# A change to a kernel

A Trainium2 kernel in raw Bass. Each change is traced through the code before it is run; then its result is given, and at the end why.

## The inputs

The reference program's inputs, by name, type and shape:

~~~text
x: float32 [32, 128, 128]
ctx_512: float32 [32, 128, 64]
g_xattn: float32 [1]
g_ffn: float32 [1]
L0_xattn_Wq: float32 [128, 1024]
L0_xattn_Wk: float32 [64, 1024]
L0_xattn_Wv: float32 [64, 1024]
L0_xattn_Wo: float32 [1024, 128]
L0_xattn_bo: float32 [128]
L0_ffn_gate_w: float32 [32, 128]
L0_ffn_gate_bias: float32 [32]
L0_ffn_expert_gate: float32 [32, 64, 128]
L0_ffn_expert_up: float32 [32, 64, 128]
L0_ffn_expert_down: float32 [32, 128, 64]
L0_ffn_shared_gate: float32 [128, 128]
L0_ffn_shared_up: float32 [128, 128]
L0_ffn_shared_down: float32 [128, 128]
~~~

## The kernel

This version passes the check below. Parts that the changes do not touch are left out, as marked.

~~~python
from contextlib import ExitStack
import concourse.bass as bass
from concourse import mybir
F32 = mybir.dt.float32
F32R = mybir.dt.float32r
BF16 = mybir.dt.bfloat16
I32 = mybir.dt.int32
ACT = mybir.ActivationFunctionType
ALU = mybir.AluOpType
AX_X = mybir.AxisListType.X
P = 128
NB = 32
D = 128
HEADS, HD, CD = 16, 64, 64
PAIRS = HEADS // 2
CB = 4
NCH = NB // CB
CT = CB * P
NE, EI = 32, 64
GROUPS, GE = 4, 8
GROUPS_TAKEN = 2
UNITS = NE // 2 + 1
FW = UNITS * P
WCOLS = 3 * FW
WSTEP = WCOLS // NB
# ... lines 26 to 34 left out
LAG = 4
SLOTS = 6
ROUTE_FROM, ROUTE_PLACES = 2 * 3 + 1, 21
HIDS = 5
UPS = 3
WBC_SLOTS = 4
WBC_GROUPS = (UNITS - 1) // 2
WEIGHTS_AT = 14
X2_AT = 15
# ... lines 44 to 50 stand in the diff
            return stack.enter_context(nc.sbuf_tensor(name, shape, dt))
        def sem(name):
            return stack.enter_context(nc.semaphore(name))
        def raw(ap):
            return ap.bitcast(F32)
        def flat(ap, n):
            return ap.rearrange({3: "p a b -> p (a b)", 4: "p a b c -> p (a b c)"}[n])
        x_sb = sb("x_sb", [P, NB, D])
        ident = sb("ident", [P, P])
# ... lines 60 to 62 left out
        tanh_g = sb("tanh_g", [P, 2])
        bo_bc = sb("bo_bc", [P, D])
        bo_gated = sb("bo_gated", [P, D])
# ... lines 66 to 71 left out
        tokens = area.rearrange("p a n -> p (a n)").rearrange("p (a n) -> p a n", n=CT)
        silu_g, hid = tokens[:, 0:2, :], tokens[:, 2:2 + HIDS, :]
        result, y_t = tokens[:, 2 + HIDS, :], tokens[:, 3 + HIDS, :]
        a_hi = sb("a_hi", [P, PAIRS, P], F32R)
        a_lo = sb("a_lo", [P, PAIRS, P], F32R)
        c_pair = sb("c_pair", [P, PAIRS, D])
# ... lines 78 to 97 left out
        hid_hi, hid_lo = (halves[:, i, 0:SLOTS * CT].rearrange("p (s n) -> p s n", s=SLOTS) for i in range(2))
# ... lines 99 to 124 left out
        bank = [stack.enter_context(nc.psum_tensor(f"bank{i}", [P, 512], F32)) for i in range(8)]
        scores_ps, st_ps, u_ps, ut_ps, small_ps = bank[0:2], bank[2:4], bank[4:6], bank[6], bank[7]
        early_ps = ((bank[6:8], bank[4:6]), (bank[0:2], bank[4:6]))
        gate_ps, up_ps, route_ps, y_ps, misc_ps = bank[0:2], bank[2:5], bank[5], bank[6], bank[7]
        x_in = [sem("x_in0"), sem("x_in1")]
        wqk_in, wvo_in, small_in, router_in = sem("wqk_in"), sem("wvo_in"), sem("small_in"), sem("router_in")
        keys_in = [sem(f"keys_in{b}") for b in range(CB)]
        raw_in = [sem(f"raw_in{b}") for b in range(CB)]
        wraw_in = [sem("wraw_in0"), sem("wraw_in1")]
        maxrow_in = [sem("maxrow_in0"), sem("maxrow_in1")]
        result_free = sem("result_free")
        zeroed, const_step, const_ready = sem("zeroed"), sem("const_step"), sem("const_ready")
        neg_zeroed, neg_ready = sem("neg_zeroed"), sem("neg_ready")
        tanh_ready, bo_ready = sem("tanh_ready"), sem("bo_ready")
        fold_done, ahi_ready, alo_ready, c_ready = (
            sem("fold_done"), sem("ahi_ready"), sem("alo_ready"), sem("c_ready"))
        ln_step, xn_ready = [sem("ln_step"), sem("ln2_step")], sem("xn_ready")
        xt_done, xhi_ready, xlo_ready = sem("xt_done"), sem("xhi_ready"), sem("xlo_ready")
        g_done, ghi_ready, glo_ready = sem("g_done"), sem("ghi_ready"), sem("glo_ready")
        ctxhi_ready, ctx_ready = sem("ctxhi_ready"), sem("ctx_ready")
        warm_ready = sem("warm_ready")
        waits_passed, loads_begun = sem("waits_passed"), sem("loads_begun")
        wsplit_hi, wsplit_ready = sem("wsplit_hi"), sem("wsplit_ready")
        smax_done, max_ready = sem("smax_done"), sem("max_ready")
        maxt_done, maxt_ready = sem("maxt_done"), sem("maxt_ready")
        st_done, exp_ready = sem("st_done"), sem("exp_ready")
        u_done, inv_ready, norm_ready = sem("u_done"), sem("inv_ready"), sem("norm_ready")
        ut_done, ut_ready = sem("ut_done"), sem("ut_ready")
        bias_added, attn_done, x2_ready = sem("bias_added"), sem("attn_done"), sem("x2_ready")
        x2t_ready, x2hi_ready, x2lo_ready = sem("x2t_ready"), sem("x2hi_ready"), sem("x2lo_ready")
        logits_done, sig_ready = sem("logits_done"), sem("sig_ready")
        route_step, weight_ready = sem("route_step"), sem("weight_ready")
        wt_done, wt_ready, rows_out = sem("wt_done"), sem("wt_ready"), sem("rows_out")
        wbc_in = [sem(f"wbc_in{slot}") for slot in range(WBC_SLOTS)]
        gate_done, up_done = sem("gate_done"), sem("up_done")
        silu_ready, gated_ready = sem("silu_ready"), sem("gated_ready")
# ... lines 161 to 166 stand in the diff
            eng.wait_ge(s, value)
        x_dram = x.rearrange("b n d -> n b d")
        out_dram = out.rearrange("b n d -> n b d")
        def pairs_of(h):
            return slice(4 * h, 4 * h + 4)
        def rows(q):
            return slice(q * HD, q * HD + HD)
        def in_chunks(eng, body):
            body(0, True, False)
            with eng.Fori(1, NCH - 1) as c:
                body(c, False, False)
            body(NCH - 1, False, True)
# ... lines 179 to 184 stand in the diff
            if u >= slots:
                return UNITS * c + u - slots + 1
            before = max(v for v in range(UNITS) if v % slots == u)
            return UNITS * c - UNITS + before + 1
        block = stack.enter_context(nc.Block())
        @block.sync
        def _(sp):
            def wait_first(s, value):
                wait(sp, s, value)
                sp.sem_inc(loads_begun, 1)
            def load_keys(b, t):
                sp.dma_start(ctx_keys[:, b, 0:CD], ctx_nat[:, bass.ds(t, 1), :].rearrange("m a d -> m (a d)"))\
                    .then_inc(keys_in[b], 16)
            def load_raw(b, tokens):
                for q in range(2):
                    sp.dma_start(ctx_raw[q * CD:q * CD + CD, b, :], ctx_t[:, bass.ds(tokens, P)])\
                        .then_inc(raw_in[b], 16)
            def load_weights(slot, cols):
                sp.dma_start(w_raw[:, slot, :], experts[:, bass.ds(cols, WSTEP)]).then_inc(wraw_in[slot], 16)
            def load_max_row(t, parity, before):
                wait_first(maxt_ready, t + 1)
                wait_first(st_done, 4 * before + 4)
                for q in range(2):
                    sp.dma_start(raw(max_rows[q * HD:q * HD + 1, parity, :, :]),
                                 raw(max_t[q * PAIRS:(q + 1) * PAIRS, parity, :])).then_inc(maxrow_in[parity], 16)
            def load_diag(diag, w, q, arrived):
                sp.dma_start(diag[rows(q), :, q * CD:q * CD + CD],
                             w.rearrange("(p q r) n -> q r p n", q=2, r=HD)[q]).then_inc(arrived, 16)
            sp.dma_start(x_sb[:, 0:CB, :], x_dram[:, 0:CB, :]).then_inc(x_in[0], 16)
            sp.dma_start(wq_pair, wq_t.rearrange("(p r) n -> r p n", r=P)).then_inc(wqk_in, 16)
            sp.wait_ge(zeroed, 2)
# ... lines 216 to 220 left out
            sp.dma_start(wo_pair, wo.rearrange("(p r) n -> r p n", r=P)).then_inc(wvo_in, 16)
# ... lines 222 to 225 left out
            sp.dma_start(bo_bc[:], bo.rearrange("(a n) -> a n", a=1).broadcast_to([P, D])).then_inc(small_in, 16)
# ... lines 227 to 232 left out
            sp.dma_start(router_w[:], router_t).then_inc(router_in, 16)
            sp.dma_start(x_sb[:, CB:NB, :], x_dram[:, CB:NB, :]).then_inc(x_in[1], 16)
            for slot in range(2):
                load_weights(slot, slot * WSTEP)
            sp.wait_ge(const_ready, 1)
# ... lines 238 to 252 left out
            in_chunks(sp, attention)
            def store_rows(c):
                wait_first(wt_ready, c + 1)
                sp.dma_start(rows_dram[bass.ds(c, 1), :, :].rearrange("a e n -> (a e) n"), weight_rows[:])\
                    .then_inc(rows_out, 16)
            def load_group(c, g):
                if g == 0:
                    wait_first(rows_out, 16 * c + 16)
                if g >= WBC_SLOTS:
                    wait_first(hid_ready, UNITS * c + 2 * (g - WBC_SLOTS) + 3)
                elif not isinstance(c, int) or c > 0:
                    wait_first(hid_ready, UNITS * (c - 1) + 2 * (g + WBC_GROUPS - WBC_SLOTS) + 3)
                for i in range(2):
                    picked = rows_dram[bass.ds(c, 1), 4 * g + i:4 * g + i + 3:2, :].broadcast_to([EI, 2, CT])
                    sp.dma_start(wbc[i * EI:(i + 1) * EI, g % WBC_SLOTS, :, :], picked)\
                        .then_inc(wbc_in[g % WBC_SLOTS], 16)
            def store_result(c):
                wait_first(result_ready, c + 1)
                sp.dma_start(out_dram[:, bass.ds(c * CB, CB), :], result.rearrange("p (b d) -> p b d", b=CB))\
                    .then_inc(result_free, 16)
            def experts_of(c, first, last):
                for g in range(WBC_SLOTS, WBC_GROUPS):
                    if g == WBC_GROUPS - 1 and not first:
                        store_result(c - 1)
# ... lines 277 to 280 left out
                        load_group(c + 1, g)
            sp.sem_inc(result_free, 16)
            store_rows(0)
            for g in range(WBC_SLOTS):
# ... lines 285 to 292 stand in the diff
            nc.gpsimd.memset(wv_diag, 0.0).then_inc(zeroed, 1)
            nc.gpsimd.memset(ones_col[:], 1.0).then_inc(const_step, 1)
            nc.gpsimd.memset(ident[:], 0.0).then_inc(const_step, 1)
            nc.gpsimd.memset(raw(max_rows[:]), 0.0).then_inc(const_ready, 1)
# ... lines 297 to 300 left out
            nc.gpsimd.affine_select(out=ident[:], in_=ident[:], compare_op=ALU.not_equal, fill=1.0, base=0,
                                    pattern=[[-1, P]], channel_multiplier=1).then_inc(const_ready, 1)
            def split_context(b, t, c):
# ... lines 304 to 306 left out
                nc.gpsimd.tensor_tensor(ctx_hi[:, b, :], ctx_raw[:, b, :], ones_col[:].broadcast_to([P, P]), ALU.mult)\
                    .then_inc(ctxhi_ready, 1)
                pool.wait_ge(ctxhi_ready, t + 1)
                nc.gpsimd.tensor_tensor(ctx_lo[:, b, :], ctx_raw[:, b, :], raw(ctx_hi[:, b, :]), ALU.subtract)\
                    .then_inc(ctx_ready, 1)
            def split_weights(slot, t, nth, contexts):
                cols = bass.ds(t * WSTEP, WSTEP)
                pool.wait_ge(wraw_in[slot], 16 * nth + 16)
                pool.wait_ge(ctx_ready, contexts)
                nc.gpsimd.tensor_tensor(w_hi[:, cols], w_raw[:, slot, :], ones_col[:].broadcast_to([P, WSTEP]),
                                        ALU.mult).then_inc(wsplit_hi, 1)
                pool.wait_ge(wsplit_hi, t + 1)
                nc.gpsimd.tensor_tensor(w_lo[:, cols], w_raw[:, slot, :], raw(w_hi[:, cols]), ALU.subtract)\
                    .then_inc(wsplit_ready, 1)
            def add_bias(t, c):
                pool.wait_ge(xn_ready, CB * (c + 1))
                tile = x_sb[:, bass.ds(t, 1), :].rearrange("p a d -> p (a d)")
                nc.gpsimd.tensor_tensor(tile, tile, bo_gated[:], ALU.add).then_inc(bias_added, 1)
# ... lines 325 to 328 left out
            def attention(c, first, last):
                for b in range(CB):
                    t = CB * c + b
                    split_weights(b % 2, t, 2 * c + b // 2, NB if last else t + CB)
# ... lines 333 to 336 left out
            pool.wait_ge(x_in[1], 16)
            in_chunks(pool, attention)
            def x2t_low(c, parity):
                pool.wait_ge(x2hi_ready, c + 1)
# ... lines 341 to 347 stand in the diff
                    nc.gpsimd.tensor_tensor(hid_lo[:, u % SLOTS, :], hid[:, u % HIDS, :], raw(hid_hi[:, u % SLOTS, :]),
                                            ALU.subtract).then_inc(hidlo_ready, 1)
                    if u == 4 and not last:
                        x2t_low(c + 1, 1 - parity)
# ... lines 352 to 354 left out
        def _(act):
            def xt_high(i):
                act.wait_ge(xt_done, i + 1)
                wait(act, g_done, 8 * i)
                nc.scalar.activation(xnt_hi[:], ut_ps[:], ACT.Copy).then_inc(xhi_ready, 1)
            def g_high(g, ring, banks=range(4)):
                for j in banks:
                    act.wait_ge(g_done, 4 * g + j + 1)
                    wait(act, st_done, 8 * g - 8)
                    nc.scalar.activation(g_hi[:, ring, 2 * j:2 * j + 2, :],
                                         bank[j][:].rearrange("p (h n) -> p h n", h=2), ACT.Copy)\
                        .then_inc(ghi_ready, 1)
            def max_out(t, parity, loads_before):
                act.wait_ge(maxt_done, t + 1)
                wait(act, maxrow_in[parity], 32 * loads_before)
                nc.scalar.activation(max_t[:, parity, :], small_ps[0:HEADS, 0:P], ACT.Copy).then_inc(maxt_ready, 1)
            def ut_out(t, parity, r):
                act.wait_ge(ut_done, 2 * t + r + 1)
                wait(act, attn_done, t - 1)
                nc.scalar.activation(u_t[:, parity, 4 * r:4 * r + 4, :],
                                     ut_ps[:].rearrange("p (h n) -> p h n", h=4), ACT.Copy).then_inc(ut_ready, 1)
            def x2t_out(c, ps=misc_ps):
                act.wait_ge(xt_done, NCH + c + 1)
                wait(act, x2lo_ready, c)
                nc.scalar.activation(x2t[:], ps[:], ACT.Copy).then_inc(x2t_ready, 1)
            def x2t_high(c, parity):
                act.wait_ge(x2t_ready, c + 1)
                wait(act, up_done, UNITS * (c - 1))
                nc.scalar.activation(x2t_hi[:, parity, :], x2t[:], ACT.Copy).then_inc(x2hi_ready, 1)
            def sigmoid_high(c, ps=route_ps):
                act.wait_ge(logits_done, c + 1)
                nc.scalar.activation(ps[:, 3 * CB * NE:4 * CB * NE], ps[:, 0:CB * NE], ACT.Tanh, scale=0.5).then_inc(sig_ready, 1)
            def sigmoid_low(c, ps=route_ps):
                act.wait_ge(route_step, ROUTE_STEPS * c + 1)
                nc.scalar.activation(silu_low[:], ps[:, CB * NE:2 * CB * NE], ACT.Silu).then_inc(sig_ready, 1)
            for i in range(2):
                act.wait_ge(fold_done, i + 1)
                half = slice(4 * i, 4 * i + 4)
# ... lines 393 to 396 left out
            nc.scalar.activation(tanh_g[:], gates[:], ACT.Tanh).then_inc(tanh_ready, 1)
            act.wait_ge(tanh_ready, 1)
            nc.scalar.activation(bo_gated[:], bo_bc[:], ACT.Copy, scale=tanh_g[:, 0:1]).then_inc(bo_ready, 1)
            g_high(0, 0)
            for i in range(2):
                act.wait_ge(fold_done, i + 3)
                nc.scalar.activation(c_pair[:, 4 * i:4 * i + 4, :], u_ps[i][:].rearrange("p (h n) -> p h n", h=4),
                                     ACT.Copy, scale=tanh_g[:, 0:1]).then_inc(c_ready, 1)
# ... lines 405 to 413 left out
            def attention(c, first, last):
                for b in range(CB):
# ... lines 416 to 420 left out
                    if not (first and b == 0):
                        ut_out(t - 1, (b - 1) % 2, 0)
                    if b == 1:
                        if last:
                            x2t_out(0, ut_ps)
                        else:
                            xt_high(c + 1)
                    if last and b == 2:
# ... lines 429 to 439 stand in the diff
                act.wait_ge(wt_done, c + 1)
# ... lines 441 to 456 stand in the diff
                    if u == 2:
                        act.wait_ge(hid_ready, UNITS * c + 1)
                    else:
                        wait(act, gated_ready, (UNITS - 1) * c + (u - 2 if u > 0 else 0))
                    nc.scalar.activation(silu_g[:, u % 2, :], gate_ps[u % 2][:], ACT.Silu).then_inc(silu_ready, 1)
                    if u >= 2:
# ... lines 463 to 468 stand in the diff
                        x2t_out(c + 1)
                    if routed_at(c, u, 1):
                        x2t_high(c + 1, 1 - parity)
                    if routed_at(c, u, 2):
                        sigmoid_high(c + 1)
                    if routed_at(c, u, 3):
                        sigmoid_low(c + 1)
                    if u == WEIGHTS_AT + 1 and not last:
                        weights_out(c + 1)
# ... lines 478 to 484 stand in the diff
                dve.wait_ge(s, value)
                dve.sem_inc(waits_passed, 1)
            def ln_level(which, n, t, level):
                base, stepped = LN_STEPS * n, ln_step[which]
                v, w = var_eps[:, which, :], half_var[:, which, :]
                i, newton_op = divmod(level - 5, 3)
                if level == 0:
                    for b in range(CB):
                        nc.vector.bn_stats(bn6[:, which, b, :],
                                           x_sb[:, bass.ds(t + b, 1), :].rearrange("p a d -> p (a d)"))\
                            .then_inc(stepped, 1)
                elif level == 1:
# ... lines 497 to 499 left out
                elif level == 2:
                    dve.wait_ge(stepped, base + 2 * CB)
                    nc.vector.tensor_scalar(v, mean_var[:, which, :, 1], EPS, None, ALU.add).then_inc(stepped, 1)
                    nc.vector.tensor_scalar(w, mean_var[:, which, :, 1], EPS, -0.5, ALU.add, ALU.mult)\
                        .then_inc(stepped, 1)
                elif level == 3:
# ... lines 506 to 508 left out
                    nc.vector.tensor_copy(mean2[:, bass.ds(t, CB)] if which else mean1[:], mean_var[:, which, :, 0])\
                        .then_inc(stepped, 1)
                elif level == 4:
                    dve.wait_ge(stepped, base + 2 * CB + 4)
                    nc.vector.tensor_scalar(guess[:, which, 0, :], rsqrt_bits[:, which, :], GUESS_SCALE, None, ALU.mult)\
                        .then_inc(stepped, 1)
                else:
                    r, better = guess[:, which, i, :], guess[:, which, (i + 1) % NEWTON_STEPS, :]
                    if i == NEWTON_STEPS - 1:
                        better = rstd2[:, bass.ds(t, CB)] if which else rstd[:]
                    square, product = newton[:, which, 0, :], newton[:, which, 1, :]
                    dve.wait_ge(stepped, base + 2 * CB + 5 + 3 * i + newton_op)
                    if newton_op == 0:
                        ins = nc.vector.tensor_tensor(square, r, r, ALU.mult)
                    elif newton_op == 1:
                        ins = nc.vector.tensor_tensor(product, square, w, ALU.mult)
                    else:
                        ins = nc.vector.scalar_tensor_tensor(better, product, 1.5, r, ALU.add, ALU.mult)
                    ins.then_inc(stepped, 1)
            def ln_apply(n, t):
                dve.wait_ge(ln_step[0], LN_STEPS * (n + 1))
                wait(dve, xt_done, n)
                for b in range(CB):
                    nc.vector.tensor_scalar(xn[:, b, :], x_sb[:, bass.ds(t + b, 1), :].rearrange("p a d -> p (a d)"),
                                            mean1[:, b:b + 1], rstd[:, b:b + 1], ALU.subtract, ALU.mult)\
                        .then_inc(xn_ready, 1)
            def ln2_apply(n, t):
                dve.wait_ge(ln_step[1], LN_STEPS * (n + 1))
                wait(dve, xt_done, NCH + n)
                for b in range(CB):
                    nc.vector.tensor_scalar(xn[:, b, :], x_sb[:, bass.ds(t + b, 1), :].rearrange("p a d -> p (a d)"),
                                            mean2[:, bass.ds(t + b, 1)], rstd2[:, bass.ds(t + b, 1)],
                                            ALU.subtract, ALU.mult).then_inc(xn_ready, 1)
            def xt_low(i):
                dve.wait_ge(xhi_ready, i + 1)
                nc.vector.tensor_tensor(xnt_lo[:], ut_ps[:], raw(xnt_hi[:]), ALU.subtract).then_inc(xlo_ready, 1)
            def g_low(g, ring, banks=range(4)):
                for j in banks:
                    dve.wait_ge(ghi_ready, 4 * g + j + 1)
                    nc.vector.tensor_tensor(g_lo[:, ring, 2 * j:2 * j + 2, :],
                                            bank[j][:].rearrange("p (h n) -> p h n", h=2),
                                            raw(g_hi[:, ring, 2 * j:2 * j + 2, :]), ALU.subtract)\
                        .then_inc(glo_ready, 1)
            def take_max(t, parity, h, q, ps=scores_ps):
                dve.wait_ge(smax_done, 4 * t + 2 * h + q + 1)
                wait(dve, maxt_done, t - 1)
                first = q * PAIRS + 4 * h
                nc.vector.tensor_reduce(row_max[:, parity, first:first + 4],
                                        ps[q][:].rearrange("p (h m) -> p h m", h=4), AX_X, ALU.max)\
                    .then_inc(max_ready, 1)
            def normalise(t, parity, h, q):
                k = 2 * h + q
                u = u_ps[q][:, 0:4 * (CD + 1)].rearrange("p (h d) -> p h d", h=4)
                dve.wait_ge(u_done, 4 * t + k + 1)
                wait(dve, inv_ready, 4 * t + k - 3)
                nc.vector.reciprocal(inv_sum[:, k, :], u[:, :, CD]).then_inc(inv_ready, 1)
                dve.wait_ge(inv_ready, 4 * t + k + 1)
                wait(dve, ut_done, 2 * (t - 2) + h + 1)
# ... lines 567 to 577 stand in the diff
            def so_far(c, alone=False):
                (wait_first if alone else dve.wait_ge)(route_step, ROUTE_STEPS * c + counted[0])
            counted = [0]
            routed = [route_ps]
# ... lines 582 to 591 left out
            def logits_below(c, ps=route_ps):
                counted[0], routed[0] = 0, ps
                dve.wait_ge(sig_ready, 2 * c + 1)
                step(nc.vector.tensor_scalar(quarter(1), quarter(0), -1.0, None, ALU.min))
            def sigmoid_high(c):
                dve.wait_ge(sig_ready, 2 * c + 2)
                step(nc.vector.reciprocal(quarter(1), quarter(1)))
                step(nc.vector.tensor_scalar(risen[:], quarter(3), 0.5, 0.5, ALU.mult, ALU.add))
            def sigmoid_low(c):
                so_far(c)
                step(nc.vector.tensor_tensor(quarter(1), silu_low[:], quarter(1), ALU.mult))
            def sigmoid_rise(c):
                so_far(c)
                step(nc.vector.tensor_tensor(risen[:], risen[:], quarter(1), ALU.subtract))
            def sigmoid_risen(c):
                so_far(c)
                step(nc.vector.scalar_tensor_tensor(risen[:], quarter(0), -1.0, risen[:], ALU.is_gt, ALU.mult))
# ... lines 609 to 638 left out
            def mask_experts(c):
                so_far(c)
                step(nc.vector.tensor_tensor(
                    flat(masked[:], 3).rearrange("p (b e) -> p b e", e=GE),
                    quarter(3).rearrange("p (b e) -> p b e", e=GE),
                    flat(group_mask[:], 3).unsqueeze(2).broadcast_to([P, CB * GROUPS, GE]), ALU.mult))
# ... lines 645 to 652 left out
            def picked_scores(c):
                so_far(c)
                step(nc.vector.scalar_tensor_tensor(quarter(0), flat(expert_left[:], 3), PICKED,
                                                    quarter(2), ALU.is_equal, ALU.mult))
            def picked_sum(c):
                so_far(c)
                step(nc.vector.tensor_reduce(weight_sum(0), by_tile(quarter(0)), AX_X, ALU.add))
            def picked_guard(c):
                so_far(c)
                step(nc.vector.tensor_scalar(weight_sum(1), weight_sum(0), 1e-20, None, ALU.add))
# ... lines 663 to 665 left out
            def weights_of(c):
# ... lines 667 to 669 left out
                nc.vector.scalar_tensor_tensor(weight[:], by_tile(quarter(0)), ROUTED_SCALING,
                                               weight_inv[:].unsqueeze(2).broadcast_to([P, CB, NE]),
                                               ALU.mult, ALU.mult).then_inc(weight_ready, 1)
            route_levels = (
# ... lines 674 to 679 stand in the diff
            for q in range(2):
                nc.vector.memset(raw(neg_ones[q * HD:q * HD + 1, :]), -1.0).then_inc(neg_ready, 1)
            dve.wait_ge(x_in[0], 16)
            for level in range(LN_LEVELS):
                ln_level(0, 0, 0, level)
            ln_apply(0, 0)
            for i in range(2):
                dve.wait_ge(ahi_ready, i + 1)
                half = slice(4 * i, 4 * i + 4)
                nc.vector.scalar_tensor_tensor(a_lo[:, half, :], scores_ps[i][:].rearrange("p (h n) -> p h n", h=4), SCALE,
                                               raw(a_hi[:, half, :]), ALU.mult, ALU.subtract).then_inc(alo_ready, 1)
# ... lines 691 to 702 left out
            def attention(c, first, last):
                for b in range(CB):
                    t = CB * c + b
                    for h in range(2):
                        step_of_chunk = 2 * b + h
# ... lines 708 to 710 left out
                        if h == 1 and not (first and b < 2):
                            residual(t - 2)
                        if not last:
                            for level in LN_AT.get(step_of_chunk, ()):
                                ln_level(0, c + 1, t - b + CB, level)
                            if step_of_chunk == 2:
                                ln_apply(c + 1, t - b + CB)
                        if not first:
                            for level in LN2_AT.get(step_of_chunk, ()):
                                ln_level(1, c - 1, t - b - CB, level)
# ... lines 721 to 729 stand in the diff
                                    g_low(2 * c + 2 + b // 2, b // 2)
                                normalise(t, b % 2, 0, q)
                            elif not (first and b == 0):
                                normalise(t - 1, (b - 1) % 2, 1, q)
                        if step_of_chunk == 2 and not last:
# ... lines 735 to 745 stand in the diff
                if routed_at(c, u, 2) and place == 1:
                    route_levels[0](c + 1)
                at, places, levels = 2 * (u - (c == 0)) + place - ROUTE_FROM, ROUTE_PLACES, len(route_levels) - 1
# ... lines 749 to 760 stand in the diff
                dve.wait_ge(silu_ready, n + 1)
                dve.wait_ge(up_done, n + 1)
                if u == 0:
                    wait(dve, hidlo_ready, free_of(HIDS, c, u))
                    nc.vector.tensor_tensor(hid[:, u % HIDS, :], silu_g[:, u % 2, :], up_ps[u % UPS][:], ALU.mult)\
                        .then_inc(hid_ready, 1)
                else:
                    nc.vector.tensor_tensor(up_ps[u % UPS][:], silu_g[:, u % 2, :], up_ps[u % UPS][:], ALU.mult)\
                        .then_inc(gated_ready, 1)
            def weigh_hidden(c, u):
                dve.wait_ge(gated_ready, (UNITS - 1) * c + u)
                wait(dve, hidlo_ready, free_of(HIDS, c, u))
                group, i = divmod(u - 1, 2)
                dve.wait_ge(wbc_in[group % WBC_SLOTS], 32 * (WBC_GROUPS // WBC_SLOTS * c + group // WBC_SLOTS + 1))
                nc.vector.tensor_tensor(hid[:, u % HIDS, :], up_ps[u % UPS][:], wbc[:, group % WBC_SLOTS, i, :],
                                        ALU.mult).then_inc(hid_ready, 1)
# ... lines 777 to 785 stand in the diff
                    if u > 1:
                        weigh_hidden(c, u - 1)
                    levels_at(c, parity, u, 1, first, last)
                    if u == X2_AT and c + 2 < NCH:
                        ln2_apply(c + 2, CB * (c + 2))
                    if u == 6 and not first:
# ... lines 792 to 798 stand in the diff
                (wh, wl), (xh, xl) = w, x
                nc.tensor.matmul(ps, wh, xh, start=start, stop=False)
                nc.tensor.matmul(ps, wl, xh, start=False, stop=False)
                return nc.tensor.matmul(ps, wh, xl, start=False, stop=stop)
            def transpose_norm(n, ps):
                pe.wait_ge(xn_ready, CB * n + CB)
                for i in range(CB):
                    ins = nc.tensor.transpose(ps[:, i * P:(i + 1) * P], xn[:, i, :], ident[:])
                ins.then_inc(xt_done, 1)
            def g_project(ring, chunk, bank_free):
                pe.wait_ge(xlo_ready, chunk + 1)
                for j in range(4):
# ... lines 811 to 814 left out
                    for i in range(2):
                        p = 2 * j + i
                        cols = slice(ring * 2 * P, (ring + 1) * 2 * P)
                        ins = split_product(bank[j][:, i * 2 * P:(i + 1) * 2 * P],
                                            (a_hi[:, p, :], a_lo[:, p, :]), (xnt_hi[:, cols], xnt_lo[:, cols]))
                    ins.then_inc(g_done, 1)
            def max_scores(t, b, nth, h, ps=scores_ps):
                pe.wait_ge(ghi_ready, 4 * nth + 2 * h + 2)
                if ps is scores_ps:
# ... lines 824 to 827 left out
                cols = slice((b % 2) * P, (b % 2 + 1) * P)
                for i in range(4):
                    for q in range(2):
                        ins = nc.tensor.matmul(ps[q][:, i * P:(i + 1) * P],
                                               g_hi[rows(q), (b // 2) % 2, 4 * h + i, cols], ctx_hi[rows(q), b % CB, :],
                                               start=True, stop=True)
                        if i == 3:
                            ins.then_inc(smax_done, 1)
            def transpose_max(t, parity):
                pe.wait_ge(max_ready, 4 * t + 4)
                wait(pe, x2_ready, t - 3)
                wait(pe, maxt_ready, t)
                nc.tensor.transpose(small_ps[0:HEADS, 0:P], row_max[:, parity, :], ident[:]).then_inc(maxt_done, 1)
            def scores(t, b, nth, h, loads, projections):
                if h == 0:
                    pe.wait_ge(maxrow_in[b % 2], 32 * loads)
                    pe.wait_ge(glo_ready, 4 * (nth if projections is None else projections - 1) + 4)
                wait(pe, exp_ready, 4 * t + 2 * h)
                cols = slice((b % 2) * P, (b % 2 + 1) * P)
# ... lines 847 to 849 left out
                for q in range(2):
                    nc.tensor.matmul(st_ps[q][:], ctx_lo[rows(q), b, :], g_hi[rows(q), b // 2, pairs_of(h), cols],
                                     start=False, stop=False)
                for q in range(2):
                    nc.tensor.matmul(st_ps[q][:], ctx_hi[rows(q), b, :], g_lo[rows(q), b // 2, pairs_of(h), cols],
# ... lines 855 to 858 left out
            def weigh(t, b, h, q, loads):
# ... lines 860 to 864 left out
                for i in range(4):
                    ins = nc.tensor.matmul(u_ps[q][:, i * (CD + 1):(i + 1) * (CD + 1)],
                                           probs_t[:, k, i, :], ctx_keys[:, b, :], start=True, stop=True)
                ins.then_inc(u_done, 1)
            def transpose_u(t, parity, r):
                pe.wait_ge(norm_ready, 4 * t + 2 * r + 2)
                wait(pe, ut_ready, 2 * t + r)
                for i in range(4):
                    ins = nc.tensor.transpose(ut_ps[:, i * P:(i + 1) * P],
                                              u_norm[:, parity, 4 * r + i, :, :].rearrange("p q d -> p (q d)"), ident[:])
                ins.then_inc(ut_done, 1)
            def route(c, ps):
                pe.wait_ge(x2t_ready, c + 1)
                for i in range(CB):
                    ins = nc.tensor.matmul(ps[:, i * NE:(i + 1) * NE], x2t[:, i * P:(i + 1) * P], router_w[:],
                                           start=True, stop=True)
                ins.then_inc(logits_done, 1)
            def transpose_weights(c, ps):
                pe.wait_ge(weight_ready, c + 1)
# ... lines 884 to 893 stand in the diff
            def fold(left, right, banks):
                for i in range(2):
                    for j in range(4):
                        p = 4 * i + j
                        ins = nc.tensor.matmul(banks[i][:, j * P:(j + 1) * P], left[:, p, :], right[:, p, :],
                                               start=True, stop=True)
                    ins.then_inc(fold_done, 1)
            def keep_busy(products, ps=small_ps):
                for _ in range(products):
                    nc.tensor.matmul(ps[:], c_pair[:, 0, :], c_pair[:, 0:4, :], start=True, stop=True)
# ... lines 904 to 912 left out
            fold(wv_diag, wo_pair, u_ps)
# ... lines 914 to 923 left out
            def attention(c, first, last):
                for b in range(CB):
# ... lines 926 to 946 left out
                    if last and b == CB - 1:
                        pe.wait_ge(x2_ready, t - 2)
                    if not (first and b < 2):
                        project_out(t - 2, b % 2, t + 1 if last and b == CB - 1 else t + 2)
# ... lines 951 to 963 left out
                    weigh(t, b, 0, 1, c + 1)
            pe.wait_ge(neg_ready, 2)
            in_chunks(pe, attention)
            transpose_u(NB - 1, (NB - 1) % 2, 0)
# ... lines 968 to 994 stand in the diff
                    if u == 0:
# ... lines 996 to 1017 stand in the diff
                            pe.wait_ge(wt_ready, c + 1)
                        else:
                            pe.wait_ge(x2t_ready, c + 2)
                        transpose_y(c - 1)
                    if u == WEIGHTS_AT and not last:
                        if first:
                            pe.wait_ge(x2t_ready, 2)
# ... lines 1025 to 1038 stand in the diff
    import numpy as np
    import concourse.bacc as bacc
    from concourse.bass_utils import run_bass_kernel_spmd
    lay = np.ascontiguousarray
    ctx = np.asarray(ctx_512)
    def up(w, shared):
        return np.concatenate([np.asarray(shared).T, np.asarray(w).reshape(NE * EI, D).T], axis=1)
    down = np.concatenate([np.asarray(L0_ffn_shared_down).T,
                           np.asarray(L0_ffn_expert_down).transpose(0, 2, 1).reshape(NE * EI, D)], axis=0)
    down = down.reshape(UNITS, P, D).transpose(1, 0, 2).reshape(P, FW)
    experts = np.concatenate([up(L0_ffn_expert_gate, L0_ffn_shared_gate), up(L0_ffn_expert_up, L0_ffn_shared_up), down],
                             axis=1)
    arrays = {
        "x": lay(x), "ctx_nat": lay(ctx.transpose(1, 0, 2)), "ctx_t": lay(ctx.reshape(NB * P, CD).T),
# ... lines 1053 to 1058 left out
    ins = [nc.dram_tensor(n, a.shape, F32, kind="ExternalInput").ap() for n, a in arrays.items()]
    out = nc.dram_tensor("out", (NB, P, D), F32, kind="ExternalOutput").ap()
    build(nc, *ins, out)
    r = run_bass_kernel_spmd(nc, [arrays], core_ids=[0])
    return r.results[0]["out"]
~~~

## The check

Each version is built for the chip and then run in the instruction-level simulator with its race detector on. The run must end, and the outputs must be finite and agree with the reference within bounds. A version can fail by a data race, a semaphore race, a deadlock, NaN or inf, wrong values, a read of memory that it has not written, or a refusal by the build. The simulator fills memory that was never written with NaN and refuses most reads of bytes that still belong to an earlier tile. The race detector takes semaphore waits and drains, with what follows from them, as order. Queue order serves between TensorE's matmuls and transposes, except in the row-tile case below; on another engine it does not order a compute instruction's write after an earlier compute instruction's read, whatever the distance. It also counts as data races, when nothing orders them, two engines on one PSUM bank and 32-partition quadrant, reads included; two matmuls from different row tiles of one tiling mode into one bank and quadrant; and two Pool instructions in which different Q7 cores both read or both write the same 16 partitions, the cores being counted from each operand's start partition. A wait on an engine's compute instruction covers its earlier compute instructions. Most reads of SBUF or PSUM bytes last written under another tensor's name are refused, padding included.

## Change 1, to the kernel above

~~~diff
--- before.py
+++ after.py
@@ -44,7 +44,7 @@
 LN_LEVELS = 5 + 3 * NEWTON_STEPS
 LN_AT = {0: range(0, 9), 1: range(9, 12), 2: range(12, LN_LEVELS)}
 LN2_AT = {4: range(0, 6), 5: range(6, 9), 6: range(9, LN_LEVELS)}
-ROUTE_LEVELS = 13
+SEAM = (1, 7, 11, 15, 18, 21)
 def build(nc, x, ctx_nat, ctx_t, g_xattn, g_ffn, wq_t, wk_t, wv_t, wo, bo, router_t, router_bias, experts, out):
     with ExitStack() as stack:
         def sb(name, shape, dt=F32):
@@ -161,6 +161,7 @@
         hid_ready, hidhi_ready, hidlo_ready = sem("hid_ready"), sem("hidhi_ready"), sem("hidlo_ready")
         down_done, yt_ready = sem("down_done"), sem("yt_ready")
         y_done, result_ready = sem("y_done"), sem("result_ready")
+        last_lo_ready, halves_out = sem("last_lo_ready"), [sem("half_out0"), sem("half_out1")]
         def wait(eng, s, value):
             if isinstance(value, int) and value <= 0:
                 return
@@ -179,6 +180,8 @@
         def in_all_chunks(body):
             for c in range(NCH):
                 body(c, c % 2, c == 0, c == NCH - 1)
+        def halved(half):
+            return slice(half * CT // 2, (half + 1) * CT // 2)
         def routed_at(c, u, offset):
             return c + 1 < NCH and u == offset + (c == 0)
         def free_of(slots, c, u):
@@ -285,8 +288,14 @@
                 load_group(0, g)
             for c in range(NCH):
                 experts_of(c, c == 0, c == NCH - 1)
-            store_result(NCH - 1)
-            sp.wait_ge(result_free, 16 * NCH + 16)
+            for i in range(2):
+                wait_first(result_ready, NCH + i)
+                b = CB * (NCH - 1) + i * CB // 2
+                sp.dma_start(out_dram[:, b:b + CB // 2, :],
+                             result[:, halved(i)].rearrange("p (b d) -> p b d", b=CB // 2)).then_inc(halves_out[i], 16)
+            sp.wait_ge(result_free, 16 * NCH)
+            for i in range(2):
+                sp.wait_ge(halves_out[i], 16)
         @block.gpsimd
         def _(pool):
             nc.gpsimd.memset(wk_diag, 0.0).then_inc(zeroed, 1)
@@ -341,7 +350,7 @@
                 nc.gpsimd.tensor_tensor(x2t_lo[:, parity, :], x2t[:], raw(x2t_hi[:, parity, :]), ALU.subtract)\
                     .then_inc(x2lo_ready, 1)
             def experts_low(c, parity, first, last):
-                for u in range(UNITS):
+                for u in range(UNITS - 1 if last else UNITS):
                     n = UNITS * c + u
                     pool.wait_ge(hidhi_ready, n + 1)
                     wait(pool, down_done, free_of(SLOTS, c, u))
@@ -429,11 +438,11 @@
                         x2t_high(0, 0)
                     exp_of(t, 1, 0)
                     exp_of(t, 1, 1)
+                    if not (first and b == 0):
+                        ut_out(t - 1, (b - 1) % 2, 1)
                     if last and b == 2:
                         sigmoid_high(0, scores_ps[1])
                         sigmoid_low(0, scores_ps[1])
-                    if not (first and b == 0):
-                        ut_out(t - 1, (b - 1) % 2, 1)
                     if b % 2 == 1 and not last:
                         g_high(2 * c + 2 + b // 2, b // 2)
             def weights_out(c, ps=misc_ps):
@@ -441,16 +450,15 @@
                 wait(act, rows_out, 16 * c)
                 nc.scalar.activation(weight_rows[:], ps[0:NE, :], ACT.Copy).then_inc(wt_ready, 1)
             in_chunks(act, attention)
-            ut_out(NB - 1, (NB - 1) % 2, 0)
-            weights_out(0, up_ps[1])
-            ut_out(NB - 1, (NB - 1) % 2, 1)
+            for r in range(2):
+                ut_out(NB - 1, (NB - 1) % 2, r)
             def hidden_high(c, u):
                 act.wait_ge(hid_ready, UNITS * c + u + 1)
                 wait(act, down_done, free_of(SLOTS, c, u))
                 nc.scalar.activation(hid_hi[:, u % SLOTS, :], hid[:, u % HIDS, :], ACT.Copy).then_inc(hidhi_ready, 1)
-            def y_out(c):
+            def y_out(c, cols=slice(0, CT)):
                 act.wait_ge(down_done, UNITS * (c + 1))
-                nc.scalar.activation(y_t, y_ps[:], ACT.Copy).then_inc(yt_ready, 1)
+                nc.scalar.activation(y_t[:, cols], y_ps[:, cols], ACT.Copy).then_inc(yt_ready, 1)
             def experts_of(c, parity, first, last):
                 for u in range(UNITS):
                     act.wait_ge(gate_done, UNITS * c + u + 1)
@@ -463,6 +471,8 @@
                         hidden_high(c, u - 2)
                     elif not first:
                         hidden_high(c - 1, UNITS - 2 + u)
+                    if u == 0 and first:
+                        weights_out(0, y_ps)
                     if u == LAG - 1 and not first:
                         y_out(c - 1)
                     if routed_at(c, u, 0):
@@ -478,7 +488,8 @@
             in_all_chunks(experts_of)
             for u in (UNITS - 2, UNITS - 1):
                 hidden_high(NCH - 1, u)
-            y_out(NCH - 1)
+            for i in range(2):
+                y_out(NCH - 1, halved(i))
         @block.vector
         def _(dve):
             def wait_first(s, value):
@@ -567,11 +578,11 @@
                 nc.vector.tensor_tensor(u_norm[:, parity, pairs_of(h), q, :], u[:, :, 0:CD],
                                         inv_sum[:, k, :].unsqueeze(2).broadcast_to([P, 4, CD]), ALU.mult)\
                     .then_inc(norm_ready, 1)
-            def residual(t):
+            def residual(t, projected=small_ps[:, D:2 * D]):
                 dve.wait_ge(bias_added, t + 1)
                 dve.wait_ge(attn_done, t + 1)
                 tile = x_sb[:, bass.ds(t, 1), :].rearrange("p a d -> p (a d)")
-                nc.vector.tensor_tensor(tile, small_ps[:, D:2 * D], tile, ALU.add).then_inc(x2_ready, 1)
+                nc.vector.tensor_tensor(tile, projected, tile, ALU.add).then_inc(x2_ready, 1)
             def step(ins):
                 ins.then_inc(route_step, 1)
                 counted[0] += 1
@@ -674,6 +685,9 @@
                 logits_below, sigmoid_high, sigmoid_low, sigmoid_rise, sigmoid_risen, scores_of, choices,
                 best_in_groups, group_scores, best_groups, take_groups, mark_groups, mask_groups, mask_experts,
                 best_experts, mark_experts, picked_scores, picked_sum, picked_guard, picked_inverse, weights_of)
+            def route_chunk_0(a, b):
+                for level in route_levels[a:b]:
+                    level(0)
             nc.vector.memset(c_pair[:, 0:4, :], 0.0).then_inc(warm_ready, 1)
             nc.vector.memset(raw(neg_ones[:]), 0.0).then_inc(neg_zeroed, 1)
             dve.wait_ge(neg_zeroed, 1)
@@ -721,9 +735,10 @@
                         if last:
                             if step_of_chunk == 1:
                                 ln2_apply(0, 0)
-                            if b == CB - 1:
-                                for level in route_levels[1 + ROUTE_LEVELS * h:1 + ROUTE_LEVELS * (h + 1)]:
-                                    level(0)
+                            if step_of_chunk == 6:
+                                route_chunk_0(SEAM[0], SEAM[1])
+                            if step_of_chunk == 7:
+                                route_chunk_0(SEAM[1], SEAM[2])
                         for q in range(2):
                             if h == 1:
                                 if q == 1 and b % 2 == 1 and not last:
@@ -735,11 +750,16 @@
                             xt_low(c + 1)
                         if step_of_chunk == 5 and last:
                             route_levels[0](0, scores_ps[1])
+                        if step_of_chunk == 7 and last:
+                            route_chunk_0(SEAM[2], SEAM[3])
             in_chunks(dve, attention)
             for q in range(2):
                 normalise(NB - 1, (NB - 1) % 2, 1, q)
+            route_chunk_0(SEAM[3], SEAM[4])
             residual(NB - 2)
-            residual(NB - 1)
+            route_chunk_0(SEAM[4], SEAM[5])
+            ln2_apply(1, CB)
+            residual(NB - 1, u_ps[0][:, 0:D])
             def levels_at(c, parity, u, place, first, last):
                 if first and place == 1 and 1 <= u <= LN_LEVELS:
                     ln_level(1, NCH - 1, NB - CB, u - 1)
@@ -749,12 +769,15 @@
                 if not last and 0 <= at < places:
                     for level in route_levels[1 + at * levels // places:1 + (at + 1) * levels // places]:
                         level(c + 1)
-            def result_of(c):
-                dve.wait_ge(y_done, c + 1)
+            def result_of(c, half=None):
+                cols, batches = slice(0, CT), slice(CB * c, CB * c + CB)
+                if half is not None:
+                    cols, batches = halved(half), slice(CB * c + half * CB // 2, CB * c + (half + 1) * CB // 2)
+                dve.wait_ge(y_done, c + 1 + (half or 0))
                 dve.wait_ge(result_free, 16 * c + 16)
                 nc.vector.scalar_tensor_tensor(
-                    result, misc_ps[:], tanh_g[:, 1:2],
-                    x_sb[:, bass.ds(CB * c, CB), :].rearrange("p b d -> p (b d)"), ALU.mult, ALU.add)\
+                    result[:, cols], (route_ps if half else misc_ps)[:, cols], tanh_g[:, 1:2],
+                    x_sb[:, batches, :].rearrange("p b d -> p (b d)"), ALU.mult, ALU.add)\
                     .then_inc(result_ready, 1)
             def gate_up(c, u):
                 n = UNITS * c + u
@@ -777,9 +800,7 @@
             def experts_of(c, parity, first, last):
                 for u in range(UNITS):
                     if u == 0:
-                        if first:
-                            ln2_apply(1, CB)
-                        else:
+                        if not first:
                             weigh_hidden(c - 1, UNITS - 1)
                     gate_up(c, u)
                     levels_at(c, parity, u, 0, first, last)
@@ -792,7 +813,11 @@
                         result_of(c - 1)
             in_all_chunks(experts_of)
             weigh_hidden(NCH - 1, UNITS - 1)
-            result_of(NCH - 1)
+            dve.wait_ge(hidhi_ready, UNITS * NCH)
+            nc.vector.tensor_tensor(hid_lo[:, (UNITS - 1) % SLOTS, :], hid[:, (UNITS - 1) % HIDS, :],
+                                    raw(hid_hi[:, (UNITS - 1) % SLOTS, :]), ALU.subtract).then_inc(last_lo_ready, 1)
+            for i in range(2):
+                result_of(NCH - 1, i)
         @block.tensor
         def _(pe):
             def split_product(ps, w, x, start=True, stop=True):
@@ -884,10 +909,9 @@
                 for i in range(CB):
                     ins = nc.tensor.transpose(ps[0:NE, i * P:(i + 1) * P], weight[:, i, :], ident[:])
                 ins.then_inc(wt_done, 1)
-            def project_out(t, parity, maxima):
+            def project_out(t, parity, maxima, ps=small_ps[:, D:2 * D]):
                 pe.wait_ge(ut_ready, 2 * t + 2)
                 pe.wait_ge(maxt_ready, maxima)
-                ps = small_ps[:, D:2 * D]
                 for p in range(PAIRS):
                     ins = nc.tensor.matmul(ps, u_t[:, parity, p, :], c_pair[:, p, :], start=p == 0, stop=p == PAIRS - 1)
                 ins.then_inc(attn_done, 1)
@@ -968,27 +992,29 @@
             for q in range(2):
                 weigh(NB - 1, CB - 1, 1, q, NCH)
             pe.wait_ge(exp_ready, 4 * NB)
-            transpose_weights(0, up_ps[1])
             pe.wait_ge(x2_ready, NB - 2)
             project_out(NB - 2, NB % 2, NB)
             transpose_u(NB - 1, (NB - 1) % 2, 1)
-            pe.wait_ge(x2_ready, NB - 1)
-            project_out(NB - 1, (NB - 1) % 2, NB)
+            project_out(NB - 1, (NB - 1) % 2, NB, u_ps[0][:, 0:D])
             def weight_halves(kind, u):
                 cols = slice(kind * FW + u * P, kind * FW + (u + 1) * P)
                 return w_hi[:, cols], w_lo[:, cols]
             x2_halves = [(x2t_hi[:, i, :], x2t_lo[:, i, :]) for i in range(2)]
             def down(c, u):
                 n = UNITS * c + u
-                pe.wait_ge(hidlo_ready, n + 1)
+                if n == UNITS * NCH - 1:
+                    pe.wait_ge(last_lo_ready, 1)
+                else:
+                    pe.wait_ge(hidlo_ready, n + 1)
                 if u == 0:
                     wait(pe, yt_ready, c)
                 split_product(y_ps[:], weight_halves(2, u), (hid_hi[:, u % SLOTS, :], hid_lo[:, u % SLOTS, :]),
                               start=u == 0, stop=u == UNITS - 1).then_inc(down_done, 1)
-            def transpose_y(c):
-                pe.wait_ge(yt_ready, c + 1)
-                for i in range(CB):
-                    ins = nc.tensor.transpose(misc_ps[:, i * P:(i + 1) * P], y_t[:, i * P:(i + 1) * P], ident[:])
+            def transpose_y(c, half=None):
+                pe.wait_ge(yt_ready, c + 1 + (half or 0))
+                ps = route_ps if half else misc_ps
+                for i in range(CB) if half is None else range(half * CB // 2, (half + 1) * CB // 2):
+                    ins = nc.tensor.transpose(ps[:, i * P:(i + 1) * P], y_t[:, i * P:(i + 1) * P], ident[:])
                 ins.then_inc(y_done, 1)
             def experts_of(c, parity, first, last):
                 for u in range(UNITS):
@@ -996,22 +1022,25 @@
                         pe.wait_ge(x2lo_ready, c + 1)
                     wait(pe, silu_ready, free_of(2, c, u))
                     split_product(gate_ps[u % 2][:], weight_halves(0, u), x2_halves[parity]).then_inc(gate_done, 1)
-                    if first and u == 1:
-                        pe.wait_ge(wt_ready, 1)
+                    if first and u == 2:
+                        pe.wait_ge(x2_ready, NB)
                     wait(pe, hid_ready, free_of(UPS, c, u))
                     split_product(up_ps[u % UPS][:], weight_halves(1, u), x2_halves[parity]).then_inc(up_done, 1)
+                    if first and u == LAG:
+                        pe.wait_ge(wt_ready, 1)
                     if u >= LAG:
                         down(c, u - LAG)
                     elif not first:
                         down(c - 1, UNITS - LAG + u)
                     if u == 0 and first:
+                        transpose_weights(0, y_ps)
+                        pe.wait_ge(x2_ready, NB - 1)
                         transpose_norm(NCH + 1, misc_ps)
                     if u == UNITS - 1 and c + 2 < NCH:
                         pe.wait_ge(wt_ready, c + 2)
                         transpose_norm(NCH + c + 2, misc_ps)
                     if routed_at(c, u, 1):
-                        if not first:
-                            pe.wait_ge(weight_ready, c + 1)
+                        pe.wait_ge(weight_ready if c else x2_ready, c + 1 if c else NB)
                         route(c + 1, route_ps)
                     if u == 5 and not first:
                         if last:
@@ -1025,14 +1054,13 @@
                         else:
                             pe.wait_ge(result_ready, c)
                         transpose_weights(c + 1, misc_ps)
-            pe.wait_ge(weight_ready, 1)
-            pe.wait_ge(x2_ready, NB)
             pe.wait_ge(ut_ready, 2 * NB)
             pe.wait_ge(wsplit_ready, NB)
             in_all_chunks(experts_of)
             for u in range(UNITS - LAG, UNITS):
                 down(NCH - 1, u)
-            transpose_y(NCH - 1)
+            for i in range(2):
+                transpose_y(NCH - 1, i)
 def kernel(x, ctx_512, g_xattn, g_ffn, L0_xattn_Wq, L0_xattn_Wk, L0_xattn_Wv, L0_xattn_Wo, L0_xattn_bo,
            L0_ffn_gate_w, L0_ffn_gate_bias, L0_ffn_expert_gate, L0_ffn_expert_up, L0_ffn_expert_down,
            L0_ffn_shared_gate, L0_ffn_shared_up, L0_ffn_shared_down):
~~~

### Trace

1. The hunks, in order.
   - ROUTE_LEVELS becomes SEAM.
   - `last_lo_ready` and `halves_out` are new semaphores; `halved` is a new helper.
   - SP stores the last result in two halves.
   - Pool skips its last low half.
   - ACT swaps `ut_out` with the chunk-0 sigmoids, moves `weights_out(0)` to unit 0 from `y_ps` (bank 6), and halves the last `y_out`.
   - DVE spreads chunk-0 routing over five places, moves `ln2_apply(1, CB)` ahead of `residual(NB - 1)`, reads that residual from `u_ps[0]` (bank 4), and adds the last `hid_lo` and halved results.
   - PE projects tile 31 into bank 4, transposes chunk-0 weights into bank 6, drops two waits before the experts (`weight_ready` 1, `x2_ready` NB), adds waits at units 0, 2 and 4, and halves the last `transpose_y`, using bank 5 for half 1.

2. SEAM. `route_levels` has 21 entries. Level 0 runs at step 5; then come 1:7, 7:11, 11:15, 15:18 and 18:21. Each level runs once, in order. `counted` is reset only by `logits_below`, and chunk 1's starts after chunk 0's end. The count holds.

3. The ACT swap. DVE step 6 runs `sigmoid_high`, which waits `sig_ready` 2. Those increments now follow `ut_out(NB-3, .., 1)`, which needs `ut_done` 60, hence `norm_ready` 120. That comes from `normalise(NB-3, .., 1, q)` at DVE step 4, before step 6. The PE order inside the iteration is left out; the printed lines show no cycle.

4. Bank 1 holds chunk-0 routing until `weights_of(0)`, and is also `gate_ps[1]`. Does gate unit 1 write it too early? At unit 0 PE runs `transpose_weights(0, y_ps)`, which begins `pe.wait_ge(weight_ready, 1)`, and gate unit 1 follows on PE. Closed. Bank 0's last readers are behind `max_ready` through `transpose_max`, and banks 2 and 3 are behind `exp_ready, 4 * NB`.

5. Bank 6. `transpose_weights(0, y_ps)` overwrites `ut_ps`, whose last ACT read is `ut_out(31, .., 1)`; `pe.wait_ge(ut_ready, 2 * NB)` precedes it. ACT reads it in `weights_out(0, y_ps)` after `wt_done` 1, and `down(0, 0)` at u=4 follows `pe.wait_ge(wt_ready, 1)`. Before that wait PE needs at u=4 `hid_ready` 2, which follows from wt_ready, the row store and `wbc`. Nothing in that path needs PE past u=4, so there is no cycle.

6. Bank 4. `project_out(NB - 1, .., u_ps[0])` waits `ut_ready` 64. That follows `ut_done` 64 and `norm_ready` 128, so both last `normalise` reads are done. `residual(NB-1)` reads it after `attn_done` 32. `up_ps[2]` is first written at u=2, after `pe.wait_ge(x2_ready, NB)`. Closed. Bank 7 at unit 0 is behind `x2_ready` 31, i.e. the read in `residual(30)`. Bank 5 for `route(1)` is covered by `norm_ready` too.

7. The ends. `result_free` reaches 16 + 7·16 = 128, which both DVE (16·7+16) and SP (16·8) ask. `result_ready` is 7 after chunk 6, then 8 and 9; SP waits 8 and 9. `y_done` and `yt_ready` go 8, 9 likewise. Columns are 0:256 and 256:512; batches 28:30 and 30:32. Half 1 goes into bank 5, so PE's second transposes and DVE's first read use different banks, as the Trainium skill's PSUM page on bank collisions requires.

8. The last low half. `hid_lo` slot 16 % 6 = 4 was last read by `down(7, 10)`. DVE waits `hidhi_ready` 136, and ACT's `hidden_high(7, 16)` waited `down_done` 17·7 + 11 = 130, which covers that read. PE takes `last_lo_ready` for n = 135, and `hidlo_ready` 135 still serves `down(7, 15)`. Closed.

9. The removed waits. The old `pe.wait_ge(x2_ready, NB)` stood before every expert matmul. What else did it order? On DVE, `residual(NB - 1)` writes `x_sb` tile 31. At u=1, place 1, `levels_at` calls `ln_level(1, NCH - 1, NB - CB, 0)`. Its level 0 runs `bn_stats` on tiles 28 to 31 with no wait of its own. Formerly `gate_up(0, 0)` waited `silu_ready` 1, behind gate unit 0, behind `x2_ready` 32, so the write was known finished.

10. The same path now, DVE after `residual(31)`:
    - u=0: no `weigh_hidden`. `gate_up(0, 0)` waits `silu_ready` 1 and `up_done` 1; `hidlo_ready` has a non-positive value, so no wait. `levels_at` does nothing.
    - u=1: `gate_up(0, 1)` waits `silu_ready` 2 and `up_done` 2. `u > 1` is false, so no `weigh_hidden`. Then `bn_stats` reads tile 31.

11. Do `silu_ready` 2 or `up_done` 2 imply `x2_ready` 32? Ahead of the experts PE waits `ut_ready` 64 and `wsplit_ready` 32; up to `up_done` 2 it then waits `x2lo_ready` 1, `weight_ready` 1, `x2_ready` 31 and `xn_ready` 40. The last is from `ln2_apply(1, CB)`, now issued before `residual(NB - 1)`, so it covers nothing after itself. `free_of(2, 0, 1)` = −1 and `free_of(UPS, 0, 1)` = −17+16+1 = 0 give no wait. The wait for 32 stands at `if first and u == 2`, one unit later. ACT before silu 1 waits `gate_done` 2 and `gated_ready` −1, i.e. nothing; its `weights_out(0, y_ps)` waits `wt_done` 1, again behind `weight_ready` only. `hid_ready` 1, which would cover the residual, is first asked by ACT at u=2.

12. Does DVE order it alone? The Trainium skill's Vector engine page says the drain between operations does not make a same-engine read after write safe without a semaphore; it also measured that one intervening operation removed the stale read, and two `gate_up` operations intervene here. On silicon the value would probably be right. The check, however, takes semaphore waits and drains as order and grants queue order to TensorE. In the attention loop the analogous pair is closed, because `normalise` at step 3 waits `inv_ready` from a DVE instruction issued after the residual. Tile 30 is still covered through `x2_ready` 31 at unit 0; only tile 31 has lost its order.

13. Forecast. Banks, counts and the halved tail close. The finding is the write of `x_sb` tile 31 by `residual(NB - 1)` against the `bn_stats` read at unit 1 of chunk 0, unordered by any printed wait on any schedule. A data race is expected; the doubt is whether the detector credits Vector queue order over two intervening operations.

Verdict before the run: it fails with a data race (chance of passing: 30 in 100).

### Result

The version failed with a data race.

~~~text
RaceCondition: Single-core race (core 0)
READ(x_sb) without proper synchronization with prior op WRITE(x_sb) which is DVE instruction #913, but this READ is only synchronized with DVE instructions through #912.
Prior Instruction I-3862 : DVE TensorTensor wait:S[attn_done]>=32 out=[dt.float32@x_sb_set+3968:[[4096, 128], [1, 128]]] in=[dt.float32@bank4_set:[[512, 128], [1, 128]], dt.float32@x_sb_set+3968:[[4096, 128], [1, 128]]] op=AluOpType.add  update:S[x2_ready]++1
Current Instruction I-3872 : DVE BNStats out=[dt.float32@bn6_set+42:[[48, 128], [1, 6]]] in=[dt.float32@x_sb_set+3968:[[4096, 128], [1, 128]]]  update:S[ln2_step]++1
~~~

## Trying a fix

Steps 9 to 12 found this: DVE #913 is `residual(NB - 1)` raising `x2_ready` to 32, and the BNStats read of tile 31 (offset 3968) is ordered only through #912. The read needs its own `x2_ready` wait for NB, leaving PE's early start intact.

~~~diff
--- before.py
+++ after.py
@@ -763,4 +763,6 @@
             def levels_at(c, parity, u, place, first, last):
                 if first and place == 1 and 1 <= u <= LN_LEVELS:
+                    if u == 1:
+                        dve.wait_ge(x2_ready, NB)
                     ln_level(1, NCH - 1, NB - CB, u - 1)
                 if routed_at(c, u, 2) and place == 1:
~~~

The wait for `x2_ready` 32 stands before all four `bn_stats`, so the write of tile 31 is finished before its read. The residual precedes it on DVE and needs only `bias_added` 32 and `attn_done` 32, which PE gives before the experts, so no cycle arises. No count changes. The risk left is a second fault that the first one hid, in the left-out lines or the halved tail, whose printed waits close. Chance of passing: 87 in 100.

The patched version passed the check.

The run confirms that the wait for `x2_ready` 32 removes the reported race and that the check finds no second fault; the patched version was not run on a chip. It cures the fault: the wait asks for the residual's own increment. One clause of the try is wrong: PE gives `attn_done` 32, but `bias_added` is raised by Pool in `add_bias`, whose calls stand in left-out lines. PE's early start stays. Just before the unit-0 `gate_up` would be another place, earlier than needed.

## Why change 1 failed

The deciding rule is the checker's: waits and drains give order, and DVE queue order does not. Before the change `pe.wait_ge(x2_ready, NB)` stood ahead of all expert matmuls, so `silu_ready` in `gate_up` implied the write.

On a chip harm is unlikely: the Trainium skill's Vector engine page measured that one intervening DVE operation removed the stale reads it tested. Here two `gate_up` operations and three BNStats intervene. This pair was not run on a chip.

The trace in hindsight. Step 11 decided it, by following waits up to `up_done` 2 and asking whether one of them covers the newest write. Step 13 left open whether the detector credits Vector queue order across intervening operations; the result settles that it does not, even with the three earlier BNStats added to the two `gate_up` operations that step 12 counted. Step 3 rested on left-out PE lines for the absence of a cycle. The patched version, which keeps the swap and the halved tail, passed, so the check found no fault in what steps 3 to 8 closed.

To carry over. When a wait on one engine is moved later, list what it ordered for other engines through their semaphores, including a Vector write and a later Vector read of the same tile, and check that some wait still covers the newest write.
